# Attention solve: reload of the reversed M blocks with swapped columns, one wider join matmul per pair, and a new position for the first solve step among the projections and convolution taps

A Trainium2 kernel in raw Bass, reviewed for correctness before it was run.

## The reference

~~~python
import numpy as np
import jax
import jax.numpy as jnp
def _softmax(x, axis=-1):
    return jax.nn.softmax(x, axis=axis)
def _gelu(x):
    return jax.nn.gelu(x, approximate=True)
def _silu(x):
    return jax.nn.silu(x)
def _sigmoid(x):
    return jax.nn.sigmoid(x)
def _layernorm(x, axis=-1, eps=1e-05):
    m = jnp.mean(x, axis=axis, keepdims=True)
    v = jnp.var(x, axis=axis, keepdims=True)
    return (x - m) / jnp.sqrt(v + eps)
def _scatter_add(tgt, idx, src, axis=0):
    return tgt.at[idx].add(src)
def _segment_sum(src, seg, n):
    return jax.ops.segment_sum(src, seg, n)
kernel_name = 'mk_decoder_postln_d1_seqx_r4_0f22d7'
def setup_inputs(seed: int=0):
    np.random.seed(seed)
    _w = jnp.asarray
    def _rec_inputs():
        import jax
        import jax.numpy as jnp
        _rk = jax.random.key(seed)
        x = 0.0001212 + 1 * jax.random.normal(jax.random.fold_in(_rk, 1), (4, 512, 512), jnp.float32)
        _lenS = 512 - jax.random.randint(jax.random.fold_in(_rk, 7), (4,), 0, max(1, 512 // 4) + 1, jnp.int32)
        _lenS2 = 512 - jax.random.randint(jax.random.fold_in(_rk, 8), (4,), 0, max(1, 512 // 4) + 1, jnp.int32)
        _ctx_2048P = jax.random.normal(jax.random.fold_in(_rk, 11), (4, 16, 512), jnp.float32)
        _ctx_2048c = jax.random.dirichlet(jax.random.fold_in(_rk, 511), 0.3 * jnp.ones((16,), jnp.float32), (4, 512))
        _ctx_2048t = jnp.einsum('bsk,bkd->bsd', _ctx_2048c, _ctx_2048P)
        _ctx_2048t = _ctx_2048t * jax.lax.rsqrt(jnp.mean(jnp.square(_ctx_2048t)) + 1e-12) * 0.953939
        ctx_2048 = 0.000173663 + 1.0001 * (_ctx_2048t + 0.3 * jax.random.normal(jax.random.fold_in(_rk, 611), (4, 512, 512), jnp.float32))
        return (x, ctx_2048)
    x, ctx_2048 = _rec_inputs()
    def _L0_attn_setup():
        import jax, jax.numpy as jnp
        import numpy as np
        HIDDEN = 512
        HV, HK = (32, 16)
        DK, DV = (128, 128)
        KCONV = 4
        KEY_DIM = HK * DK
        VAL_DIM = HV * DV
        CONV_DIM = 2 * KEY_DIM + VAL_DIM
        EPS = 1e-06
        def _l2norm(x):
            return x / jnp.sqrt(jnp.sum(x * x, axis=-1, keepdims=True) + 1e-06)
        key = jax.random.key(seed)
        ks = jax.random.split(key, 9)
        B, S = (2, 256)
        def w(k, shape, sc=0.02):
            return jax.random.normal(k, shape, jnp.float32) * sc
        return {'hidden_states': jax.random.normal(ks[0], (B, S, HIDDEN), jnp.float32), 'conv_w': w(ks[1], (CONV_DIM, 1, KCONV), 0.1), 'w_qkv': w(ks[2], (HIDDEN, CONV_DIM)), 'w_z': w(ks[3], (HIDDEN, VAL_DIM)), 'w_b': w(ks[4], (HIDDEN, HV)), 'w_a': w(ks[5], (HIDDEN, HV)), 'w_out': w(ks[6], (VAL_DIM, HIDDEN)), 'dt_bias': jnp.ones((HV,), jnp.float32), 'A_log': jnp.log(jax.random.uniform(ks[7], (HV,), jnp.float32, 0.001, 16.0)), 'norm_w': jnp.ones((DV,), jnp.float32)}
    _L0_attn_all = _L0_attn_setup()
    _L0_attn_in = {k: v for k, v in _L0_attn_all.items() if k in ('conv_w', 'w_qkv', 'w_z', 'w_b', 'w_a', 'w_out', 'dt_bias', 'A_log', 'norm_w')}
    del _L0_attn_all
    def _L0_xattn_setup():
        import jax, jax.numpy as jnp
        import numpy as np
        B_DIM, T_DIM, C_DIM = (16, 256, 512)
        def _wkv(w, u, k, v):
            Bn, Tn, Cn = k.shape
            NEG_INF = jnp.float32(-1e+38)
            def step(carry, kv_t):
                p, q, o = carry
                kt, vt = kv_t
                no = jnp.maximum(o, u + kt)
                A = jnp.exp(o - no)
                E = jnp.exp(u + kt - no)
                y = (A * p + E * vt) / (A * q + E)
                no2 = jnp.maximum(w + o, kt)
                A2 = jnp.exp(w + o - no2)
                E2 = jnp.exp(kt - no2)
                return ((A2 * p + E2 * vt, A2 * q + E2, no2), y)
            init = (jnp.zeros((Bn, Cn), k.dtype), jnp.zeros((Bn, Cn), k.dtype), jnp.full((Bn, Cn), NEG_INF, k.dtype))
            kT = jnp.moveaxis(k, 1, 0)
            vT = jnp.moveaxis(v, 1, 0)
            _, yT = jax.lax.scan(step, init, (kT, vT))
            return jnp.moveaxis(yT, 0, 1)
        key = jax.random.key(seed)
        k1, k2, k3, k4 = jax.random.split(key, 4)
        w = -jnp.exp(jax.random.normal(k1, (C_DIM,), jnp.float32))
        u = jax.random.normal(k2, (C_DIM,), jnp.float32)
        k = jax.random.normal(k3, (B_DIM, T_DIM, C_DIM), jnp.float32)
        v = jax.random.normal(k4, (B_DIM, T_DIM, C_DIM), jnp.float32)
        return {'B': B_DIM, 'T': T_DIM, 'C': C_DIM, 'w': w, 'u': u, 'k': k, 'v': v}
    _L0_xattn_all = _L0_xattn_setup()
    _L0_xattn_in = {k: v for k, v in _L0_xattn_all.items() if k in ('w', 'u')}
    del _L0_xattn_all
    def _L0_ffn_setup():
        import jax, jax.numpy as jnp
        import numpy as np
        TOPK = 4
        key = jax.random.key(seed)
        k_x, k_a, k_b, k_w, k_bias = jax.random.split(key, 5)
        b, s, h, j, a, r = (4, 512, 512, 512, 64, 16)
        x = jax.random.normal(k_x, (b, s, h), dtype=jnp.float32)
        A = jax.random.normal(k_a, (a, r, h), dtype=jnp.float32) * 0.02
        B = jax.random.normal(k_b, (a, j, r), dtype=jnp.float32) * 0.02
        W = jax.random.normal(k_w, (j, h), dtype=jnp.float32) * 0.02
        bias = jax.random.normal(k_bias, (j,), dtype=jnp.float32) * 0.02
        return {'x': x, 'A': A, 'B': B, 'W': W, 'bias': bias}
    _L0_ffn_all = _L0_ffn_setup()
    _L0_ffn_in = {k: v for k, v in _L0_ffn_all.items() if k in ('A', 'B', 'W', 'bias')}
    del _L0_ffn_all
    return {'x': x, 'ctx_2048': ctx_2048, 'L0_attn_conv_w': _L0_attn_in['conv_w'], 'L0_attn_w_qkv': _L0_attn_in['w_qkv'], 'L0_attn_w_z': _L0_attn_in['w_z'], 'L0_attn_w_b': _L0_attn_in['w_b'], 'L0_attn_w_a': _L0_attn_in['w_a'], 'L0_attn_w_out': _L0_attn_in['w_out'], 'L0_attn_dt_bias': _L0_attn_in['dt_bias'], 'L0_attn_A_log': _L0_attn_in['A_log'], 'L0_attn_norm_w': _L0_attn_in['norm_w'], 'L0_xattn_w': _L0_xattn_in['w'], 'L0_xattn_u': _L0_xattn_in['u'], 'L0_ffn_A': _L0_ffn_in['A'], 'L0_ffn_B': _L0_ffn_in['B'], 'L0_ffn_W': _L0_ffn_in['W'], 'L0_ffn_bias': _L0_ffn_in['bias']}
def reference(x, ctx_2048, L0_attn_conv_w, L0_attn_w_qkv, L0_attn_w_z, L0_attn_w_b, L0_attn_w_a, L0_attn_w_out, L0_attn_dt_bias, L0_attn_A_log, L0_attn_norm_w, L0_xattn_w, L0_xattn_u, L0_ffn_A, L0_ffn_B, L0_ffn_W, L0_ffn_bias):
    import jax
    import jax.numpy as jnp
    def _L0_attn_ref(hidden_states, conv_w, w_qkv, w_z, w_b, w_a, w_out, dt_bias, A_log, norm_w):
        import jax, jax.numpy as jnp
        import numpy as np
        HIDDEN = 512
        HV, HK = (32, 16)
        DK, DV = (128, 128)
        KCONV = 4
        KEY_DIM = HK * DK
        VAL_DIM = HV * DV
        CONV_DIM = 2 * KEY_DIM + VAL_DIM
        EPS = 1e-06
        def _l2norm(x):
            return x / jnp.sqrt(jnp.sum(x * x, axis=-1, keepdims=True) + 1e-06)
        B, S, _ = hidden_states.shape
        mixed = hidden_states @ w_qkv
        z = (hidden_states @ w_z).reshape(B, S, HV, DV)
        b = hidden_states @ w_b
        a = hidden_states @ w_a
        x = mixed.transpose(0, 2, 1)
        y = jax.lax.conv_general_dilated(x, conv_w, window_strides=(1,), padding=[(KCONV - 1, 0)], dimension_numbers=('NCH', 'OIH', 'NCH'), feature_group_count=CONV_DIM)
        mixed = jax.nn.silu(y).transpose(0, 2, 1)
        q, k, v = jnp.split(mixed, [KEY_DIM, 2 * KEY_DIM], axis=-1)
        q = q.reshape(B, S, HK, DK)
        k = k.reshape(B, S, HK, DK)
        v = v.reshape(B, S, HV, DV)
        beta = jax.nn.sigmoid(b)
        g = -jnp.exp(A_log) * jax.nn.softplus(a + dt_bias)
        rep = HV // HK
        q = jnp.repeat(q, rep, axis=2)
        k = jnp.repeat(k, rep, axis=2)
        q = _l2norm(q) * DK ** (-0.5)
        k = _l2norm(k)
        qt = q.transpose(1, 0, 2, 3)
        kt = k.transpose(1, 0, 2, 3)
        vt = v.transpose(1, 0, 2, 3)
        gt = g.transpose(1, 0, 2)
        bt = beta.transpose(1, 0, 2)
        S0 = jnp.zeros((B, HV, DK, DV), jnp.float32)
        def step(Sm, inp):
            q_, k_, v_, g_, b_ = inp
            Sm = Sm * jnp.exp(g_)[..., None, None]
            kv = jnp.einsum('bhk,bhkv->bhv', k_, Sm)
            delta = (v_ - kv) * b_[..., None]
            Sm = Sm + jnp.einsum('bhk,bhv->bhkv', k_, delta)
            o = jnp.einsum('bhk,bhkv->bhv', q_, Sm)
            return (Sm, o)
        _, o = jax.lax.scan(step, S0, (qt, kt, vt, gt, bt))
        o = o.transpose(1, 0, 2, 3)
        og = o * jax.nn.silu(z)
        var = jnp.mean(og * og, axis=-1, keepdims=True)
        on = og * jax.lax.rsqrt(var + EPS) * norm_w
        return on.reshape(B, S, VAL_DIM) @ w_out
    def _L0_xattn_ref(B, T, C, w, u, k, v):
        import jax, jax.numpy as jnp
        import numpy as np
        B_DIM, T_DIM, C_DIM = (16, 256, 512)
        def _wkv(w, u, k, v):
            Bn, Tn, Cn = k.shape
            NEG_INF = jnp.float32(-1e+38)
            def step(carry, kv_t):
                p, q, o = carry
                kt, vt = kv_t
                no = jnp.maximum(o, u + kt)
                A = jnp.exp(o - no)
                E = jnp.exp(u + kt - no)
                y = (A * p + E * vt) / (A * q + E)
                no2 = jnp.maximum(w + o, kt)
                A2 = jnp.exp(w + o - no2)
                E2 = jnp.exp(kt - no2)
                return ((A2 * p + E2 * vt, A2 * q + E2, no2), y)
            init = (jnp.zeros((Bn, Cn), k.dtype), jnp.zeros((Bn, Cn), k.dtype), jnp.full((Bn, Cn), NEG_INF, k.dtype))
            kT = jnp.moveaxis(k, 1, 0)
            vT = jnp.moveaxis(v, 1, 0)
            _, yT = jax.lax.scan(step, init, (kT, vT))
            return jnp.moveaxis(yT, 0, 1)
        return _wkv(w, u, k, v)
    def _L0_ffn_ref(x, A, B, W, bias):
        import jax, jax.numpy as jnp
        import numpy as np
        TOPK = 4
        vecs = jnp.einsum('arh,bsh->bsar', A, x)
        arrows = jnp.linalg.norm(vecs, axis=-1)
        _, idx = jax.lax.top_k(arrows, TOPK)
        routes = jax.nn.one_hot(idx, arrows.shape[-1], dtype=x.dtype).sum(-2) / TOPK
        v = jnp.einsum('bsa,bsar->bsr', routes, vecs)
        delta = jnp.einsum('bsa,ajr,bsr->bsj', routes, B, v)
        base = jnp.einsum('bsh,jh->bsj', x, W) + bias
        return base + delta
    x = _layernorm(x + _L0_attn_ref(x, L0_attn_conv_w, L0_attn_w_qkv, L0_attn_w_z, L0_attn_w_b, L0_attn_w_a, L0_attn_w_out, L0_attn_dt_bias, L0_attn_A_log, L0_attn_norm_w), axis=-1)
    x = _layernorm(x + _L0_xattn_ref(4, 512, 512, L0_xattn_w, L0_xattn_u, x, ctx_2048), axis=-1)
    x = _layernorm(x + _L0_ffn_ref(x, L0_ffn_A, L0_ffn_B, L0_ffn_W, L0_ffn_bias), axis=-1)
    return x
_drawn_inputs = setup_inputs
def setup_inputs(seed=0):
    import zlib
    import numpy as np
    out = dict(_drawn_inputs(seed))
    spreads = {'L0_attn_dt_bias': (1.0, 0.6), 'L0_attn_norm_w': (1.0, 0.6)}
    factors = {'L0_attn_w_b': 5.26,
     'L0_attn_w_a': 8.0,
     'L0_attn_A_log': 3.801,
     'L0_ffn_A': 3.967,
     'L0_ffn_B': 3.341,
     'L0_ffn_bias': 3.176}
    for name, (base, spread) in spreads.items():
        noise = np.random.default_rng([zlib.crc32(name.encode()), seed]).standard_normal(out[name].shape)
        drawn = base * np.exp(spread * noise) if base else spread * noise
        out[name] = jnp.asarray(drawn.astype(out[name].dtype))
    for name, factor in factors.items():
        out[name] = (out[name] * factor).astype(out[name].dtype)
    return out
~~~

## The kernel before

This version passed the check below.

Parts that the change does not touch are left out, as marked.

~~~python
from contextlib import ExitStack
import numpy as np
import concourse.bass as bass
from concourse import mybir
F32 = mybir.dt.float32
F32R = mybir.dt.float32r
ALU = mybir.AluOpType
ACT = mybir.ActivationFunctionType
AXX = mybir.AxisListType.X
B, S, D = 4, 512, 512
HV, HK, DH = 32, 16, 128
HJ = HV // HK
C = 128
NC = S // C
KT = D // 128
TAPS = 4
NT = B * NC
NA, NR, TOPK = 64, 16, 4
AR = NA * NR
Q = 32
NS = HK * NC
DIAG = 16 * 128 + 16
UNIT = 8 * DIAG
STEPS = 18
EPS_NORM, EPS_LN = 1e-6, 1e-5
PAIRS = (("hi", "hi"), ("hi", "lo"), ("lo", "hi"))
TERMS = [(k, a, b) for k in range(KT) for a, b in PAIRS]
SETUP_SEMS = """d_first d_in d_w d_scratch xs_hi xs_lo zeroed rows_in exs w_plus ln gates cums betas tokens w_hi w_lo""".split()
ATTENTION_SEMS = """d_x d_w d_conv d_decay d_ends d_wout d_acc d_ends_out d_M d_N d_T d_Tc
# ... lines 30 to 33 left out
TAIL_SEMS = """d_wkv d_raw0 d_raw1 d_tables d_ctx0 d_ctx1 d_ctx2 d_ctx3 d_out0 d_out1 fills
# ... lines 35 to 39 left out
def decoder_kernel(nc, a, out):
    with ExitStack() as ctx:
        t, names = {}, []
        def sb(scope, name, *shape, dtype=F32):
            full = f"{name}_{len(names)}"
            names.append(full)
            t[name] = scope.enter_context(nc.sbuf_tensor(full, list(shape), dtype))
            return t[name]
        def sems(scope, wanted):
            return {n: scope.enter_context(nc.semaphore(f"{n}_{len(names)}")) for n in wanted}
        dram = lambda name, shape: nc.dram_tensor(name, shape, F32, kind="Internal").ap()
# ... lines 51 to 53 left out
        banks = [ctx.enter_context(nc.psum_tensor(f"bank{i}", [128, 512], F32)) for i in range(8)]
# ... lines 55 to 59 left out
        with ExitStack() as attn:
            for name, *shape in (("level", Q), ("tok", B, NC, 2 * HV), ("normw", 1), ("convw", 4, TAPS),
                                 ("U", 8, 128), ("Ut", 4, 128)):
                sb(attn, name, 128, *shape)
            sb(attn, "T64", 128, 4, 64)
            for name, size in (("N16", 272), ("T16", 272), ("prods", 512), ("W16", 64)):
                sb(attn, name, 64, size)
# ... lines 67 to 83 left out
            for name, *shape in (("kq0", B, 2, C), ("kq1", B, 2, C), ("sz0", B, HJ, DH), ("sz1", B, HJ, DH),
# ... lines 85 to 88 left out
                                 ("ends0", HJ, B), ("ends1", HJ, B),
                                 ("Tc", 8, Q), ("Uc", 8, Q), ("Xc", 8, Q), ("xf", 4, 64), ("Mt", 4, 128), ("S", B, HJ, DH), ("R", B, HJ, DH),
                                 ("Dl", B, HJ, DH), ("De", B, HJ, DH), ("O", B, HJ, DH),
                                 ("ss", 8), ("f", 8), ("ron", 8)):
# ... lines 93 to 104 left out
        for name, *shape in (("A_hi", KT, AR), ("A_lo", KT, AR), ("W_hi", KT, D), ("W_lo", KT, D), ("nw", KT),
                             *((f"x2{q}{i}", KT, C) for q in ("hi", "lo") for i in range(2))):
            sb(ctx, name, 128, *shape, dtype=F32R)
        for name, rows_, size, dtype in (("w_row", 1, D, F32), ("bias_row", 2, D, F32), ("ones", 2, S, F32),
# ... lines 109 to 113 left out
def setup(nc, a, t, banks, scratch, on):
    cum, yrow, ex, wr, lg, tiny, negA = (t[n] for n in ("cum", "yrow", "ex", "wr", "lg", "tiny", "negA"))
    chunks = lambda r: r[:].rearrange("p (n c) -> p n c", c=C)
    split = lambda part, c: t[f"xs_{part}"][:, c - 1] if c else t[f"x_{part}"][:]
    of_batch = lambda b: slice(b * HV, (b + 1) * HV)
    def sync(sp):
        def load(dst, src, sem):
            sp.dma_start(dst, src).then_inc(on[sem], 16)
        def save(c):
            for part in ("hi", "lo"):
                sp.wait_ge(on[f"xs_{part}"], c + 1)
                sp.dma_start(scratch[f"x_{part}"][c], split(part, c).rearrange("p k b t -> p (k b t)").bitcast(F32)).then_inc(on["d_scratch"], 16)
# ... lines 126 to 148 left out
    def gpsimd(pool):
# ... lines 150 to 153 left out
        pool.memset(t["mhalf"][:], -0.5)
        for name in ("U", "Ut", "T64", "T16"):
            pool.memset(t[name][:], 0.0).then_inc(on["zeroed"], 1)
        pool.wait_ge(on["zeroed"], 8)
# ... lines 158 to 175 left out
    def scalar(act):
        act.wait_ge(on["d_first"], 16 * (4 + 2 * B))
        for c in range(NC):
            act.activation(split("hi", c), t["xT"][:, c], ACT.Copy).then_inc(on["xs_hi"], 1)
        act.activation(negA[:], negA[:], ACT.Exp).then_inc(on["exs"], 1)
        act.wait_ge(on["d_w"], 16 * KT)
# ... lines 182 to 200 left out
    def vector(dve):
        def low(c):
            dve.wait_ge(on["xs_hi"], c + 1)
            dve.tensor_tensor(split("lo", c), t["xT"][:, c], split("hi", c), ALU.subtract).then_inc(on["xs_lo"], 1)
        for c in range(NC):
            low(c)
# ... lines 207 to 242 left out
def attention(nc, a, t, banks, scratch, on):
# ... lines 244 to 247 left out
    by2 = lambda ap: ap.rearrange("p (b j) -> p b j", j=HJ)
    rows = lambda q: slice(Q * q, Q * q + Q)
    lo, hi = slice(0, 64), slice(64, 128)
    below = t["level"][:].unsqueeze(1).broadcast_to([128, 8, Q])
    N16, T16, prods, W16 = (t[n] for n in ("N16", "T16", "prods", "W16"))
    diagonal = lambda x, n: x[:].rearrange("p (b e) -> p b e", e=17 * n)[:, :, 0:16 * n].rearrange("p b (r c) -> p b r c", c=16)
    M_units = scratch["M"][0:8 * UNIT].rearrange("(u x) -> u x", u=8)[:, 0:128 * 128].rearrange("u (s t) -> s u t", s=128)
    M_diagonal = lambda h: scratch["M"][h * DIAG:h * DIAG + 8 * UNIT].rearrange("(b x) -> b x", x=2 * DIAG)[:, 0:16 * 128].rearrange(
        "b (s t) -> b s t", t=128)[:, :, 0:16]
# ... lines 257 to 259 left out
    M8 = t["M"][:].rearrange("p b j s -> p (b j) s")
    Tc, Uc, Xc, T64, xf, St, R, Dl, De, O, Mt, Ut = (t[n] for n in ("Tc", "Uc", "Xc", "T64", "xf", "S", "R", "Dl", "De", "O", "Mt", "Ut"))
    at = lambda u, q: rows(q if u < 4 else 3 - q)
    halves = lambda u: (lo, hi) if u < 4 else (hi, lo)
    M_at = lambda u, here, cols: M8[here, u, cols] if u < 4 else Mt[here, u - 4, cols]
    by_pair = lambda bank: bank[:, 0:256].rearrange("p (i s) -> p i s", i=4)
    small = lambda s: t[f"small{s % 2}"]
# ... lines 267 to 273 left out
    grown = lambda s: 3 * (s // NC) + min(s % NC, 3)
    scaled = lambda s: 2 * (s // NC) + min(max(s % NC - 1, 0), 2)
    wout_raw = t["w_raw"][:, 0:HJ, 0:4].rearrange("p j q n -> p j (q n)")
    solve_bank = lambda n: banks[2 + n % 2]
    blocks8 = lambda bank: bank[:, 0:256].rearrange("p (u s) -> p u s", u=8)
    def sync(sp):
        def fetch_w(h):
            if h > 1:
                sp.wait_ge(on["w_lo"], 6 * (h - 1))
            sp.wait_ge(on["wout_lo"], HJ * h)
            for k in range(KT):
                sp.dma_start(t["w_raw"][:, k], a["w_proj"][h, :, k]).then_inc(on["d_w"], 16)
        def fetch_wout(h):
            if h:
                sp.wait_ge(on["w_lo"], 6 * h)
            for j in range(HJ):
                sp.dma_start(wout_raw[:, j], a["w_out"][h, :, j]).then_inc(on["d_wout"], 16)
        for r in range(-3, NS):
            s, p, n = r + 1, r + 2, r + 3
            if r == -3:
                for b in range(B):
                    sp.dma_start(scratch["ends"].rearrange("h (c b) -> h c b", b=B)[:, :, b], t["ends"][b * HV:(b + 1) * HV],
                                 allow_slow_non_contiguous=True).then_inc(on["d_ends_out"], 16)
            if 0 <= s < NS and s % NC == 0:
                fetch_wout(s // NC)
            if 0 <= p < NS and p % NC == 0:
                if p:
                    sp.wait_ge(on["tap"], 12 * p)
                sp.dma_start(t["convw"][:], a["conv_w"][p // NC]).then_inc(on["d_conv"], 16)
            if 0 <= s < NS:
                for half in range(2):
                    sp.wait_ge(on["M"], 2 * s + half + 1)
                    sp.dma_start(M_units[:, 4 * half:4 * half + 4], M8[:, 4 * half:4 * half + 4]).then_inc(on["d_M"], 16)
                sp.wait_ge(on["d_M"], 96 * s + 32)
                for h in range(2):
                    sp.dma_start(N16[32 * h:32 * h + 32, 0:256].rearrange("p (s t) -> p s t", t=16), M_diagonal(h)).then_inc(on["d_N"], 16)
                if s:
                    sp.wait_ge(on["XF"], s)
                for q in range(4):
                    sp.dma_start(Mt[rows(3 - q)], M_units[rows(q), 4:8]).then_inc(on["d_M"], 16)
            if 0 <= p < NS:
                if p:
                    sp.wait_ge(on["P"], 2 * p)
                sp.dma_start(t["E"][:].rearrange("p j b s -> p j (b s)"),
                             decay_rows[p % NC, p // NC].partition_broadcast(128)).then_inc(on["d_decay"], 16)
            if 0 <= s < NS:
                sp.wait_ge(on["base"], STEPS * (s + 1))
                for h in range(2):
                    sp.dma_start(T_diagonal(h), T16[32 * h:32 * h + 32, 0:256].rearrange("p (t s) -> p t s", s=16)).then_inc(on["d_T"], 16)
                sp.wait_ge(on["d_T"], 32 * (s + 1))
                if s:
                    sp.wait_ge(on["d_Tc"], 144 * s)
                sp.dma_start(Tc[:, 0:4], T_blocks[:, 0:4]).then_inc(on["d_Tc"], 16)
                for q in range(4):
                    sp.dma_start(Tc[rows(3 - q), 4:8], T_blocks[rows(q), 4:8]).then_inc(on["d_Tc"], 16)
            if 0 <= p < NS:
                if p >= 2:
                    sp.wait_ge(on["S_first"], 2 * ((p - 2) // NC + 1))
                    if scaled(p - 1):
                        sp.wait_ge(on["S_next"], 2 * scaled(p - 1))
                if p == 0:
                    sp.dma_start(t["acc"][:], a["x"].rearrange("b (c p) d -> p b c d", p=128)).then_inc(on["d_acc"], 16)
                    sp.wait_ge(on["d_ends_out"], 16 * B)
                sp.dma_start(two("ends", p)[:], ends_rows[p % NC, p // NC].partition_broadcast(128)).then_inc(on["d_ends"], 16)
            if 0 < n < NS:
                sp.wait_ge(on["z"], 2 * n)
                for part in ("hi", "lo"):
                    sp.dma_start(t[f"x_{part}"][:].rearrange("p k b t -> p (k b t)").bitcast(F32), scratch[f"x_{part}"][n % NC]).then_inc(on["d_x"], 16)
            if 0 <= r and n + 1 < NS and (n + 1) % NC == 0:
                fetch_w((n + 1) // NC)
            if 0 <= s < NS:
                sp.wait_ge(on["U_done"], s + 1)
                if s:
                    sp.wait_ge(on["TR"], 2 * s)
                for q in range(4):
                    sp.dma_start(t["U"][rows(q), 4:8], Ut[rows(3 - q)]).then_inc(on["d_Tc"], 16)
        sp.wait_ge(on["d_ends"], 16 * NS)
    def tensor(pe):
        def turn_kq(s):
            for k in range(2):
                if k == 0:
                    if s:
                        pe.wait_ge(on["xf"], s)
                    pe.wait_ge(on["silu"], 4 * s + 2)
                elif s:
                    pe.wait_ge(on["U_done"], s)
                for b in range(B):
                    mm = pe.transpose(solve_bank(k)[:, b * C:(b + 1) * C], two("kq", s)[:, b, k, :], eye)
                mm.then_inc(on["kq_turned"], 1)
        def gram(s):
            kq = two("kq", s)
            for half in range(2):
                b4 = solve_bank(half)[:].rearrange("p (b k s) -> p b k s", b=2, k=2)
                pe.wait_ge(on["squares"], 2 * s + half + 1)
                for i in range(2):
                    b = 2 * half + i
                    mm = pe.matmul(b4[:, i], lhsT=kq[:, b, 0, :], rhs=kq[:, b], start=True, stop=True)
                mm.then_inc(on["gram"], 1)
        def by_token(s):
            for j in range(HJ):
                pe.wait_ge(on["P"], 2 * s + j + 1)
                pe.wait_ge(on["silu"], 4 * s + 3 + j)
                for b in range(B):
                    mm = pe.transpose(solve_bank(j)[:, b * C:(b + 1) * C], t["conv"][:, HJ + j, b * C:(b + 1) * C], eye)
                mm.then_inc(on["v_turned"], 1)
        def x_part(s, n):
            x8 = blocks8(solve_bank(0))
            if n == 0:
                pe.wait_ge(on["d_M"], 96 * (s + 1))
                pe.wait_ge(on["d_Tc"], 144 * s + 80)
                pe.wait_ge(on["Vn"], 2 * s + 1)
                for u in range(8):
                    for q in range(4):
                        here = at(u, q)
                        mm = pe.matmul(x8[here, u], lhsT=M_at(u, here, rows(q)), rhs=Tc[here, u, :], start=True, stop=True)
            else:
                pe.wait_ge(on["Tc"], s + 1)
                for i in range(4):
                    for u in (i, i + 4):
                        for q in (0, 2):
                            here = at(u, q)
                            mm = pe.matmul(x8[at(u, q + 1), u], lhsT=M_at(u, here, rows(q + 1)), rhs=Tc[here, u, :], start=True, stop=True)
            mm.then_inc(on["X"], 1)
        def y_part(s, n):
            y8 = blocks8(solve_bank(1))
            pe.wait_ge(on["Xc"], 2 * s + n + 1)
            pe.wait_ge(on["Uc"], 2 * s + n + 1)
            if n == 0:
                pe.wait_ge(on["Vn"], 2 * s + 2)
                for u in range(8):
                    for q in range(4):
                        mm = pe.matmul(y8[rows(q), u], lhsT=Uc[rows(q), u, :], rhs=Xc[rows(q), u, :], start=True, stop=True)
            else:
                for i in range(4):
                    for u in (i, i + 4):
                        for q in (1, 3):
                            here = at(u, q)
                            mm = pe.matmul(y8[here, u], lhsT=Uc[here, u, :], rhs=Xc[here, u, :], start=True, stop=True)
            mm.then_inc(on["Y"], 1)
        def join_a(s):
            x64 = by_pair(solve_bank(0))
            pe.wait_ge(on["T64"], s + 1)
            for i in range(4):
                pe.matmul(x64[hi, i], lhsT=M8[lo, i, hi], rhs=T64[lo, i, :], start=True, stop=True)
                for q in (2, 3):
                    mm = pe.matmul(x64[at(i + 4, q), i], lhsT=Mt[hi, i, rows(q)], rhs=T64[hi, i, :], start=True, stop=True)
            mm.then_inc(on["XF"], 1)
        def join_b(s):
            u64, U = by_pair(solve_bank(1)), t["U"]
            pe.wait_ge(on["xf"], s + 1)
            pe.wait_ge(on["Y4_read"], s + 1)
            for i in range(4):
                pe.matmul(u64[lo, i], lhsT=xf[hi, i, :], rhs=U[hi, i, hi], start=True, stop=True)
                mm = pe.matmul(u64[hi, i], lhsT=xf[lo, i, :], rhs=Ut[lo, i, hi], start=True, stop=True)
            mm.then_inc(on["UF"], 1)
        def read(s):
            if s % NC == 0:
                return
            kq = two("kq", s)
            for half in range(2):
                pe.wait_ge(on["acc"], 4 * (s - 1) + half + 1)
                if half == 0:
                    pe.wait_ge(on["silu"], 4 * s + 2)
                    pe.wait_ge(on["S_first"], 2 * (s // NC + 1))
                    if s % NC > 1:
                        pe.wait_ge(on["S_next"], 2 * scaled(s))
                for i in range(2):
                    b = 2 * half + i
                    mm = pe.matmul(banks[4 + half][:, i * 256:(i + 1) * 256], lhsT=kq[:, b, 0, :], rhs=St[:, b], start=True, stop=True)
                mm.then_inc(on["KS"], 1)
            for half in range(2):
                pe.wait_ge(on["acc"], 4 * (s - 1) + half + 3)
                for i in range(2):
                    b = 2 * half + i
                    mm = pe.matmul(banks[6 + half][:, i * 256:(i + 1) * 256], lhsT=kq[:, b, 1, :], rhs=St[:, b], start=True, stop=True)
                mm.then_inc(on["QS"], 1)
        def delta(s):
            rhs, U = R if s % NC else two("Vn", s), t["U"]
            for half in range(2):
                if s % NC:
                    pe.wait_ge(on["R"], 2 * later(s) + half + 1)
                else:
                    if s:
                        pe.wait_ge(on["acc"], 4 * (s - 1) + half + 1)
# ... lines 458 to 461 left out
                for i in range(4):
                    u = 4 * half + i
                    mm = pe.matmul(banks[4 + half][:, i * C:(i + 1) * C], lhsT=U[:, u, :], rhs=rhs[:, u // HJ, u % HJ], start=True, stop=True)
                mm.then_inc(on["TR"], 1)
        def output(s):
            P = two("P", s)
            for half in range(2):
# ... lines 469 to 474 left out
                for i in range(4):
                    b, j = divmod(4 * half + i, HJ)
                    mm = pe.matmul(banks[6 + half][:, i * C:(i + 1) * C], lhsT=P[:, b, j], rhs=Dl[:, b, j], start=True, stop=True)
                mm.then_inc(on["PD"], 1)
        def update(s):
            if not grows(s):
                return
            for half in range(2):
                pe.wait_ge(on["De"], 2 * grown(s) + half + 1)
                pe.wait_ge(on["K_read"], grown(s) + 1)
                for i in range(2):
                    b = 2 * half + i
                    mm = pe.matmul(banks[4 + half][:, i * 256:(i + 1) * 256], lhsT=two("K", s)[:, b], rhs=De[:, b], start=True, stop=True)
                mm.then_inc(on["SD"], 1)
        def turn(s, j):
# ... lines 490 to 494 left out
        def out(s, b, j):
            if b < 2 and j == 0:
                if s % NC == 0:
                    pe.wait_ge(on["S_first"], 2 * (s // NC) + b + 1)
                elif grows(s):
                    pe.wait_ge(on["S_next"], 2 * scaled(s) + b + 1)
                else:
                    pe.wait_ge(on["Dl"], 2 * s + b + 1)
            pe.wait_ge(on["onT_lo"], 2 * s + (2 if b >= 2 else j + 1))
            pe.wait_ge(on["wout_lo"], HJ * (s // NC) + j + 1)
            for i, (p, q) in enumerate(PAIRS):
# ... lines 506 to 509 left out
        def project(s, j):
# ... lines 511 to 521 left out
            mm.then_inc(on["proj"], 1)
        def gate(s, b, terms=range(len(TERMS))):
            half, i = divmod(b, 2)
            if i == 0:
                pe.wait_ge(on["y"], 4 * s + 3 + half)
            if b == 0 and s >= NC:
                pe.wait_ge(on["w_lo"], 6 * (s // NC))
            for n in terms:
                k, p, q = TERMS[n]
                mm = pe.matmul(banks[half][:, i * 256:(i + 1) * 256], lhsT=t[f"x_{p}"][:, k, b, :], rhs=t[f"w_{q}"][:, k, 4:6, :],
                               start=n == 0, stop=n == len(TERMS) - 1)
            if i == 1 and n == len(TERMS) - 1:
                mm.then_inc(on["z"], 1)
        for r in range(-2, NS):
            state, solve, ahead = r >= 0, 0 <= r + 1 < NS, r + 2 < NS
            if solve:
                turn_kq(r + 1)
            if state:
                read(r)
            if ahead and r % NC == 0:
                project(r + 2, 0)
            if solve:
                gram(r + 1)
            if ahead and r % NC:
                project(r + 2, 0)
            if state:
                delta(r)
            if solve:
                by_token(r + 1)
            if ahead:
                project(r + 2, 1)
            if state:
                output(r)
                update(r)
            if ahead:
                project(r + 2, 2)
                project(r + 2, 3)
                gate(r + 2, 0)
                gate(r + 2, 1)
                gate(r + 2, 2)
            if solve:
                x_part(r + 1, 0)
            if ahead:
                gate(r + 2, 3, range(0, 6))
            if state:
                turn(r, 0)
            if solve:
                y_part(r + 1, 0)
            if ahead:
                gate(r + 2, 3, range(6, 12))
            if state:
                turn(r, 1)
            if solve:
                x_part(r + 1, 1)
            if state:
                out(r, 0, 0)
                out(r, 1, 0)
            if solve:
                y_part(r + 1, 1)
            if state:
                out(r, 0, 1)
                out(r, 1, 1)
            if solve:
                join_a(r + 1)
            if state:
                out(r, 2, 0)
                out(r, 2, 1)
            if solve:
                join_b(r + 1)
            if state:
                out(r, 3, 0)
                out(r, 3, 1)
    def scalar(act):
        def lengths_kq(s):
            K = two("K", s)
            for k in range(2):
# ... lines 598 to 620 left out
        def place(s):
# ... lines 622 to 624 left out
            for q in range(4):
                act.activation(Ut[rows(3 - q), :, rows(q)], Uc[rows(3 - q), 4:8], ACT.Copy)
        def join_a(s):
            act.wait_ge(on["XF"], s + 1)
# ... lines 629 to 631 left out
        def join_b(s):
            act.wait_ge(on["UF"], s + 1)
            act.activation(t["U"][lo, 0:4, hi], by_pair(solve_bank(1))[lo], ACT.Copy)
            act.activation(Ut[hi, :, hi], by_pair(solve_bank(1))[hi], ACT.Copy).then_inc(on["U_done"], 1)
        def read(s):
            if s % NC == 0:
# ... lines 638 to 721 left out
        def silu(s, j):
            kq, y3 = two("kq", s), t["conv"][:, j].rearrange("p (b t) -> p b t", b=B)
            act.wait_ge(on["tap"], 12 * s + 3 * j + 3)
            if j < 2:
# ... lines 726 to 729 left out
                dst = kq[:, :, 1 - j, :]
            else:
                dst = y3
            act.activation(dst, y3, ACT.Silu).then_inc(on["silu"], 1)
        def gate(s, half):
            act.wait_ge(on["z"], 2 * s + half + 1)
            if s >= 2:
# ... lines 737 to 739 left out
        def split(s, j):
            if s and s % NC == 0:
                if j < 4:
                    act.wait_ge(on["proj"], 4 * (s - 1) + j + 1)
                else:
                    act.wait_ge(on["z"], 2 * s)
                act.wait_ge(on["d_w"], 16 * KT * (s // NC))
                act.activation(t["w_hi"][:, :, j], t["w_raw"][:, :, j], ACT.Copy).then_inc(on["w_hi"], 1)
        for r in range(-3, NS):
            state, solve, ahead, fresh = r >= 0, 0 <= r + 1 < NS, 0 <= r + 2 < NS, r + 3 < NS
            if solve:
                lengths_kq(r + 1)
            if state:
                read(r)
            if ahead:
                project(r + 2, 0)
            if state:
                delta(r)
            if solve:
                by_token(r + 1)
            if ahead:
                project(r + 2, 1)
            if state:
                update(r)
                if r % NC == 0:
                    split_wout(r // NC, 0)
                    split_wout(r // NC, 1)
            if ahead:
                silu(r + 2, 0)
                split(r + 2, 4)
                split(r + 2, 5)
            if fresh:
                split(r + 3, 0)
                split(r + 3, 1)
            if ahead:
                project(r + 2, 2)
            if state:
                lengths(r)
            if r == NS - 2:
                norm1(0)
            if ahead:
                project(r + 2, 3)
            if fresh:
                split(r + 3, 2)
            if ahead:
                gate(r + 2, 0)
                silu(r + 2, 1)
            if state:
                normed(r)
            if ahead:
                silu(r + 2, 2)
            if state:
                turn(r)
            if r == NS - 1:
                norm1(1)
                norm1(2)
            if ahead:
                gate(r + 2, 1)
            if fresh:
                split(r + 3, 3)
            if solve:
                place(r + 1)
                join_a(r + 1)
            if ahead:
                silu(r + 2, 3)
            if solve:
                join_b(r + 1)
    def vector(dve):
# ... lines 808 to 858 left out
        def base(s):
# ... lines 860 to 875 left out
            for m, first in ((4, 6), (8, 14)):
                count = 8 // m
                N2m, T2m = diagonal(N16, 2 * m), diagonal(T16, 2 * m)
                up, down = slice(0, m), slice(m, 2 * m)
                wide = lambda ap, at: ap.unsqueeze(at).broadcast_to([64, m, m, m])
                terms = lambda b: prods[:, b * m ** 3:(b + 1) * m ** 3].rearrange("p (i j k) -> p i j k", i=m, j=m)
                W = lambda b: W16[:, b * m * m:(b + 1) * m * m].rearrange("p (i j) -> p i j", i=m)
# ... lines 883 to 886 left out
                for b in range(count):
                    done(first + b + 1)
                    dve.tensor_reduce(W(b), terms(b), AXX, ALU.add, negate=True).then_inc(on["base"], 1)
                for b in range(count):
                    done(first + count + b + 1)
# ... lines 892 to 896 left out
        def turn_T(s, n):
            if n == 0:
                dve.wait_ge(on["d_Tc"], 144 * s + 80)
                if s:
                    dve.wait_ge(on["xf"], s)
            else:
                dve.wait_ge(on["Tc"], s + 1)
            dve.transpose(Uc[:], Tc[:]).then_inc(on["Uc"], 1)
        def x_part(s, n):
            x8 = blocks8(solve_bank(0))
            dve.wait_ge(on["X"], 2 * s + n + 1)
            if n == 0:
                op = dve.tensor_tensor(Xc[:], x8, below, ALU.mult)
            else:
                op = dve.tensor_scalar(Xc[:], x8, -1.0, None, ALU.mult)
            op.then_inc(on["Xc"], 1)
        def y_part(s, n):
# ... lines 914 to 922 left out
            for q in range(4):
                dve.tensor_copy(T64[rows(q), :, q % 2 * Q:q % 2 * Q + Q], Tc[rows(q), q // 2 * 4:q // 2 * 4 + 4])
            dve.wait_ge(on["Y"], 2 * s + 2)
            dve.tensor_copy(T64[rows(1), :, 0:Q], y8[rows(1), 0:4])
            dve.tensor_copy(T64[rows(2), :, Q:2 * Q], y8[rows(2), 4:8]).then_inc(on["T64"], 1)
            dve.wait_ge(on["Uc"], 2 * s + 2)
            if s:
                dve.wait_ge(on["TR"], 2 * s)
                dve.wait_ge(on["d_Tc"], 144 * s)
            for q in range(4):
                dve.tensor_copy(U[rows(q), 0:4, rows(q)], Uc[rows(q), 0:4])
            for q in (0, 2):
                dve.transpose(U[rows(q), 0:4, rows(q + 1)], y8[rows(q + 1), 0:4])
                op = dve.transpose(Ut[rows(3 - q), :, rows(q + 1)], y8[rows(2 - q), 4:8])
            op.then_inc(on["Y4_read"], 1)
        def output(s):
            for half in range(2):
# ... lines 940 to 943 left out
                if s % NC:
# ... lines 945 to 948 left out
                    dve.tensor_tensor(o2, o2, z2, ALU.mult).then_inc(on["og"], 1)
                else:
                    dve.wait_ge(on["z_read"], 2 * s + 2)
                    if s:
# ... lines 953 to 979 left out
        def out(s, b):
# ... lines 981 to 983 left out
            dve.tensor_tensor(t["acc"][:, b, s % NC, :], banks[4 + b][:], t["acc"][:, b, s % NC, :], ALU.add).then_inc(on["acc"], 1)
        def taps(s, j, which=range(TAPS - 1)):
            xb, y3 = t["xb"][:, j], t["conv"][:, j].rearrange("p (b t) -> p b t", b=B)
            for i in which:
                n = 12 * s + 3 * j + i
                if i == 0:
                    dve.wait_ge(on["y"], 4 * s + j + 1)
                else:
                    dve.wait_ge(on["tap"], n)
                dve.scalar_tensor_tensor(out=y3, in0=xb[:, :, i:i + C], scalar=t["convw"][:, j, i:i + 1], in1=y3,
# ... lines 994 to 1004 left out
                dve.bn_stats(st[:, b, 2:8], t["acc"][:, b, c]).then_inc(on["ln_stats"], 1)
            for b in range(B):
                dve.wait_ge(on["ln_stats"], 10 * c + b + 1)
                dve.bn_aggr(st[:, b, 0:2], st[:, b, 2:8]).then_inc(on["ln_stats"], 1)
            dve.wait_ge(on["ln_stats"], 10 * c + 8)
            dve.tensor_scalar(st[:, :, 8], st[:, :, 1], EPS_LN, None, ALU.add).then_inc(on["ln_stats"], 1)
            dve.tensor_scalar(st[:, :, 10], st[:, :, 0], -1.0, None, ALU.mult).then_inc(on["ln_stats"], 1)
        for r in range(-2, NS):
            state, solve, ahead = r >= 0, 0 <= r + 1 < NS, 0 <= r + 2 < NS
            if state:
                read(r)
            if solve:
                gram(r + 1)
            if ahead:
                taps(r + 2, 0)
            if r == NS - 2:
                norm1(0)
            if solve:
                base(r + 1)
            if r == NS - 2:
                norm1(1)
            if state:
                output(r)
                update(r)
            early = TAPS - 1 if r % NC in (0, NC - 1) else 1
            if ahead:
                taps(r + 2, 1, range(early))
            if r == NS - 1:
                norm1(2)
            if state:
                factors(r)
            if ahead:
                taps(r + 2, 1, range(early, TAPS - 1))
                taps(r + 2, 2)
            if solve:
                turn_T(r + 1, 0)
                x_part(r + 1, 0)
            if ahead:
                taps(r + 2, 3, (0,))
            if solve:
                y_part(r + 1, 0)
            if state:
                turn(r, 0)
            if solve:
                turn_T(r + 1, 1)
                x_part(r + 1, 1)
            if state:
                turn(r, 1)
            if solve:
                y_part(r + 1, 1)
            if state:
                out(r, 0)
            if ahead:
                taps(r + 2, 3, (1, 2))
            if state:
                out(r, 1)
            if ahead:
                decays(r + 2)
            if state:
                out(r, 2)
                out(r, 3)
    def gpsimd(pool):
        def gram(s):
            pool.wait_ge(on["n2"], s + 1)
            if s >= 2:
                pool.wait_ge(on["Vn"], 2 * (s - 2) + 2)
            pool.tensor_tensor(nk(s), n2(s)[:, 0:4], t["half"][:, 0:4], ALU.pow).then_inc(on["nk"], 1)
        def split_wout(h, j):
            if h:
                pool.wait_ge(on["out_proj"], 4 * NC * h)
            pool.wait_ge(on["wout_hi"], HJ * h + j + 1)
            pool.tensor_tensor(t["wout_lo"][:, j], wout_raw[:, j], t["wout_hi"][:, j], ALU.subtract).then_inc(on["wout_lo"], 1)
# ... lines 1077 to 1081 left out
        def before(s, j):
# ... lines 1083 to 1086 left out
            if s % NC == 0:
                pool.memset(xb[:, :, 0:TAPS - 1], 0.0).then_inc(on["halo"], 1)
            else:
                pool.tensor_copy(xb[:, :, 0:TAPS - 1], halo).then_inc(on["halo"], 1)
        def after(s, j):
# ... lines 1092 to 1105 left out
        for r in range(-3, NS):
            state, solve, ahead, fresh = r >= 0, 0 <= r + 1 < NS, 0 <= r + 2 < NS, r + 3 < NS
            if solve:
                gram(r + 1)
            if ahead:
                before(r + 2, 0)
                after(r + 2, 0)
# ... lines 1113 to 1121 left out
            if fresh:
                split(r + 3, 0)
                split(r + 3, 1)
            if ahead:
                after(r + 2, 2)
                after(r + 2, 3)
# ... lines 1128 to 1143 left out
def tail(nc, a, t, banks, out, on):
# ... lines 1145 to 1147 left out
    mhalf = t["mhalf"][:, 0:1]
    prev, now = slice(0, S), slice(1, S + 1)
    two = lambda name, i: t[f"{name}{i % 2}"]
    by_arrow = lambda ap: ap.rearrange("p (a r) -> p a r", a=NA)
    by_rank = lambda ap: ap.rearrange("p (r a) -> p r a", a=NA)
    tokens = lambda i: t["acc"][:, i // NC, i % NC, :]
    column = lambda name, i: t[name][:, i % KT:i % KT + 1]
    part = lambda k: slice(k * 128, (k + 1) * 128)
    joined = lambda i: banks[6 + i % 2]
    mixed = lambda i: t[f"y{(i // KT) % 2}_{i % KT}"]
# ... lines 1158 to 1191 left out
    def tensor(pe):
        def by_time(i):
# ... lines 1194 to 1196 left out
            if i:
                pe.wait_ge(on["E2"], i)
            pe.matmul(banks[0][:], lhsT=t["nw_row"][:, part(i % KT)], rhs=t["tpos"][:], start=True, stop=True)
            for c in range(NC):
                mm = pe.matmul(banks[0][:, part(c)], lhsT=t["acc"][:, i // KT, c, part(i % KT)], rhs=eye, start=False,
                               stop=True, skip_group_check=True)
            mm.then_inc(on["kk"], 1)
        def by_token(i):
# ... lines 1205 to 1266 left out
    def scalar(act):
# ... lines 1268 to 1291 left out
        def squares(i, h):
            s = slice(h * 512, (h + 1) * 512)
            act.wait_ge(on["arrows"], 2 * i + h + 1)
            if i >= 2:
# ... lines 1296 to 1340 left out
    def vector(dve):
# ... lines 1342 to 1369 left out
        def bias():
            lo = t["bias_row"]
            dve.wait_ge(on["bias_hi"], 1)
            dve.tensor_tensor(lo[:], lo[:], t["bias_hi"][:].bitcast(F32), ALU.subtract).then_inc(on["bias_lo"], 1)
            dve.wait_ge(on["bias_lo"], 1)
            dve.tensor_scalar(lo[:], lo[:], eye[0:2, 1:2], None, ALU.mult).then_inc(on["bias_lo"], 1)
            dve.wait_ge(on["bias_lo"], 2)
            dve.scalar_tensor_tensor(out=t["bias_2"][:], in0=t["bias_hi"][:].bitcast(F32), scalar=eye[0:2, 0:1], in1=lo[:], op0=ALU.mult,
# ... lines 1378 to 1551 left out
def kernel(x, ctx_2048, L0_attn_conv_w, L0_attn_w_qkv, L0_attn_w_z, L0_attn_w_b, L0_attn_w_a, L0_attn_w_out,
# ... lines 1553 to 1569 left out
    arrays = {
# ... lines 1571 to 1575 left out
        "eye4": np.tile(np.eye(128, dtype=np.float32)[:, None, :], (1, 4, 1)), "level": level,
# ... lines 1577 to 1579 left out
        "iota": np.tile(np.arange(NA, dtype=np.float32)[None, :], (128, 1)),
# ... lines 1581 to 1583 left out
    for name, v in arrays.items():
        arrays[name] = v = arr(v)
        args[name] = nc.dram_tensor(f"in_{name}", v.shape, F32, kind="ExternalInput").ap()
    out = nc.dram_tensor("out_y", (B, S, D), F32, kind="ExternalOutput").ap()
# ... lines 1588 to 1591 left out
~~~

## The change

The upper four units keep M in `Mt` with their 32-row groups reversed. The reload now also swaps the last two 32-column groups of the half that the 64-wide join reads, so that one matmul with 64 output partitions replaces two with 32. The blocks `Mt[lo, :, 0:64]`, which no matmul reads, are no longer loaded, and the counts on `d_M` follow the new number of transfers. On the tensor engine the first solve product is issued before the third gate projection, and on the vector engine the third channel's taps run after that product has been read, which shortens the solve's serial chain.

~~~diff
--- before.py
+++ after.py
@@ -303,15 +303,19 @@
             if 0 <= s < NS:
                 for half in range(2):
                     sp.wait_ge(on["M"], 2 * s + half + 1)
                     sp.dma_start(M_units[:, 4 * half:4 * half + 4], M8[:, 4 * half:4 * half + 4]).then_inc(on["d_M"], 16)
-                sp.wait_ge(on["d_M"], 96 * s + 32)
+                sp.wait_ge(on["d_M"], 160 * s + 32)
                 for h in range(2):
                     sp.dma_start(N16[32 * h:32 * h + 32, 0:256].rearrange("p (s t) -> p s t", t=16), M_diagonal(h)).then_inc(on["d_N"], 16)
                 if s:
                     sp.wait_ge(on["XF"], s)
                 for q in range(4):
-                    sp.dma_start(Mt[rows(3 - q)], M_units[rows(q), 4:8]).then_inc(on["d_M"], 16)
+                    own = slice(0, 64) if q < 2 else slice(64, 128)
+                    sp.dma_start(Mt[rows(3 - q), :, own], M_units[rows(q), 4:8, own]).then_inc(on["d_M"], 16)
+                for q in range(2):
+                    for k in (2, 3):
+                        sp.dma_start(Mt[rows(3 - q), :, rows(5 - k)], M_units[rows(q), 4:8, rows(k)]).then_inc(on["d_M"], 16)
             if 0 <= p < NS:
                 if p:
                     sp.wait_ge(on["P"], 2 * p)
                 sp.dma_start(t["E"][:].rearrange("p j b s -> p j (b s)"),
@@ -378,9 +382,9 @@
                 mm.then_inc(on["v_turned"], 1)
         def x_part(s, n):
             x8 = blocks8(solve_bank(0))
             if n == 0:
-                pe.wait_ge(on["d_M"], 96 * (s + 1))
+                pe.wait_ge(on["d_M"], 160 * (s + 1))
                 pe.wait_ge(on["d_Tc"], 144 * s + 80)
                 pe.wait_ge(on["Vn"], 2 * s + 1)
                 for u in range(8):
                     for q in range(4):
@@ -414,10 +418,9 @@
             x64 = by_pair(solve_bank(0))
             pe.wait_ge(on["T64"], s + 1)
             for i in range(4):
                 pe.matmul(x64[hi, i], lhsT=M8[lo, i, hi], rhs=T64[lo, i, :], start=True, stop=True)
-                for q in (2, 3):
-                    mm = pe.matmul(x64[at(i + 4, q), i], lhsT=Mt[hi, i, rows(q)], rhs=T64[hi, i, :], start=True, stop=True)
+                mm = pe.matmul(x64[lo, i], lhsT=Mt[hi, i, hi], rhs=T64[hi, i, :], start=True, stop=True)
             mm.then_inc(on["XF"], 1)
         def join_b(s):
             u64, U = by_pair(solve_bank(1)), t["U"]
             pe.wait_ge(on["xf"], s + 1)
@@ -557,11 +560,12 @@
                 project(r + 2, 2)
                 project(r + 2, 3)
                 gate(r + 2, 0)
                 gate(r + 2, 1)
+            if solve:
+                x_part(r + 1, 0)
+            if ahead:
                 gate(r + 2, 2)
-            if solve:
-                x_part(r + 1, 0)
             if ahead:
                 gate(r + 2, 3, range(0, 6))
             if state:
                 turn(r, 0)
@@ -1034,13 +1038,13 @@
             if state:
                 factors(r)
             if ahead:
                 taps(r + 2, 1, range(early, TAPS - 1))
-                taps(r + 2, 2)
             if solve:
                 turn_T(r + 1, 0)
                 x_part(r + 1, 0)
             if ahead:
+                taps(r + 2, 2)
                 taps(r + 2, 3, (0,))
             if solve:
                 y_part(r + 1, 0)
             if state:
~~~

## The check

The check is the build for the chip, then a run in the instruction-level simulator with its race detector on. The run must end, and the outputs must be finite and agree with the reference within bounds. The ways it can end:

A. it passes
B. a data race: two accesses to the same memory (SBUF, PSUM or DRAM) that nothing orders, a PSUM bank conflict among them
C. a semaphore race: a wait that different increments can meet, or an increment or clear that is not ordered with a wait and can change what the wait sees
D. deadlock or hang: instructions wait on each other for ever, whether the build finds the cycle, the simulator stops, or the run times out
E. NaN or inf turns up in an output or on the way
F. wrong values: finite, but they differ from the reference by more than the check allows
G. a read of memory that was never written or still holds another tile's data, or an access out of bounds
H. the build refuses the kernel: no space, an operand or instruction that the hardware rules do not allow, or a check of the builder such as low-precision accumulation
I. the chip stops the program with an error

## The review, before the run

**Counts on `d_M`.** Each step s issues two stores of M, four `own` loads and 2×2 swapped loads. That is 10 transfers, or 160.
- After the stores the value is `160 * s + 32`, and after all loads it is `160 * (s + 1)`. Both waits say so.
- The largest value is 160·64 = 10240, close to the 9216 that `d_Tc` already reaches.
- A leftover `96 * s` wait in an elided line would be too weak. The visible waits, one on sync and one on tensor, were both updated.

**Columns of `Mt`.** Partitions `rows(3 - q)` hold M rows of group q.
- For q = 0, 1 (upper partitions), columns 0:64 are loaded unchanged. `rows(5 - k)` puts M column group 2 in slot 3 and group 3 in slot 2.
- For q = 2, 3 (lower partitions), only columns 64:128 are loaded, unchanged.

**Readers of `Mt`.**
- `x_part` n = 0 reads `Mt[rows(3-q), :, rows(q)]`. The pairs (partition group, column group) are (3,0), (2,1), (1,2) and (0,3). All are loaded and none is swapped.
- `x_part` n = 1 reads (3,1) and (1,3). Both are loaded and unswapped.
- `join_a` reads `Mt[hi, i, hi]`. Old: output group 0 came from M columns 3 and output group 1 from M columns 2. New: output group 0 takes slot 2, which holds M columns 3, and group 1 takes slot 3, which holds M columns 2. The result is identical.
- `Mt[lo, :, 0:64]` is now never written, and no matmul shown reads it.

**Matmul legality.** K = 64 from partition 64, 64 output columns and output at partition 0 is the shape `join_b` already uses for `u64[lo, i]`. Outputs to `x64[hi]` and `x64[lo]` lie in different quadrants, and every product has `start=True, stop=True`, so no accumulation crosses. `mm` is still the last product issued, so `XF` covers the whole join.

**Reuse of `Mt` and the DRAM scratch.** The loads follow `sp.wait_ge(on["XF"], s)`, so the previous join has finished reading. The eight destinations are disjoint. The next store of M waits on `M`. M for s+1 comes from a gram that the tensor engine issues after `x_part(s, 0)`, which waited for all 160.

**Tensor reorder.** `x_part(r + 1, 0)` writes bank 2, and `gate(r + 2, 2)` writes bank 1.
- Losing the earlier `y` wait ahead of `x_part` opens nothing. Bank 2's last reader is covered by `pe.wait_ge(on["Vn"], 2 * s + 1)`, and the operands by `d_M` and `d_Tc`.
- Gate 2 increments nothing, so nothing that `x_part` awaits can need it.

**Vector reorder.** This place deserves the least trust. `taps(r + 2, 2)` now waits behind `X`, and scalar's `silu(r + 2, 2)` waits for those taps.
- Of the work for step r + 2, tensor issues only the projections and gates 0 and 1 before `x_part`. Gate 0 needs `y` 4s+3, which scalar's `project(r + 2, 2)` precedes, well before `silu(r + 2, 2)`.
- `Vn` comes from the by-token stage earlier in the iteration.
- `d_Tc` 144s+80 is issued by sync after `base(r + 1)`, before its `z` wait. The `tap` wait on sync asks only for taps of step r+1.
- On gpsimd, `after(r + 2, 2)` might wait for the taps. It is directly followed by `after(r + 2, 3)`, whose taps already came after the vector `x_part`. Work needed for gate 0 therefore could not sit behind that pair.
- The `tap` increments keep the order j = 0, 1, 2, 3, so the indices 12s+3j+i still match.
- `Uc` is guarded by `xf`, and `Xc` by `X`, since tensor's earlier `y_part` precedes it.

**Edges.** At r = −2 there is no solve and at r ≥ NS−2 no ahead work. The split conditions give the same calls as before.

**Numerics.** The same fp32 products are summed over the same K.

Chances: A 88%, B 3%, C 2%, D 3%, E 0.5%, F 2%, G 0.5%, H 1%, I 0%.
Forecast: A

## The result

The version passed the check. It also gave the right result on a Trainium2 chip.

## Which parts matter

Each of these was run through the same check:

- the change without its part at lines 307 to 307 (from `sp.wait_ge(on["d_M"], 96 * s + 32)`) of the kernel before: failed with a data race ("RaceCondition: Single-core race (core 0) / READ(M_scratch) without proper synchronization with prior op WRITE(M_scratch) that updates d_M_73 to 176, but this READ only waited on d_M_73 >= 160. Both are SDMA packets (numbered per (queue, engine) ring, over the whole run, in the order their producers registered them): prior is packets on HWDGE queue of SP (qSPDynamicHW) engines 0,1,2,3,4,5,6,7,8,9,10,11,12,13,14,15 (#70 on engine 0); current is packets on HWDGE queue of SP (qSPDynamicHW) engines 0,1,2,3,4,5,6,7,8,9,10,11,12,13,14,15 (#72 on engine 0): the ")
- the change without its part at lines 313 to 313 (from `sp.dma_start(Mt[rows(3 - q)], M_units[rows(q), 4:8]).then_inc(on["d_M"`) of the kernel before: deadlocked ("DeadlockException: Deadlock detected! / simulate(): machine quiescent with 22 timeline(s) still parked — deadlock: /   core 0 I-14717: parked on SemWait { wait: SyncWait { sync_type: semaphore, id: 157, ant_name: Some("X_73"), wait_mode: sem_ge_imm, wait_value: Some(1), wait_reg: None }, receive_overhead_ns: 7 }")
- the change without its part at lines 418 to 419 (from `for q in (2, 3):`) of the kernel before: gave wrong values ("output 0 (4, 512, 512): relative error 5.208e-02 (under 2e-2 is asked for); farthest at (3, 477, 423): -1.769080400466919 for -2.5198099613189697")

## Why

**The count on `d_M`.** Each step s issues two stores of M, four `own` loads and four swapped loads, which is 10 transfers or 160.
- When sync reaches `sp.wait_ge(on["d_M"], 160 * s + 32)`, that value is the total of everything issued so far. It can be met only when all of it has landed, both stores included.
- Tensor's `pe.wait_ge(on["d_M"], 160 * (s + 1))` asks for the total after the loads. The next store is held by `sp.wait_ge(on["M"], 2 * s + half + 1)`, so no later transfer can fill the count early.

The run with `96 * s + 32` kept shows the slip. At s = 1 that asks for 128, which step 0's 160 already meets. The report names a write of `M_scratch` that takes the semaphore to 176. That is 160 + 16, the first store of step 1. The `N16` load then reads DRAM that the store may not have written. The report says the read had waited for 160, not 128. This fits order inherited from tensor's wait for 160 through `M`, but the report does not give that path.

**The number of transfers.** With the old load line kept, a step issues 32 + 64 = 96.
- At s = 0 tensor stands at `pe.wait_ge(on["d_M"], 160 * (s + 1))`, before the products of `x_part(0, 0)` and before its `mm.then_inc(on["X"], 1)`.
- Sync has issued all its `d_M` transfers for that step, and its next store needs M of step 1. Tensor's `gram(1)`, from which M of step 1 would come, lies after `x_part(0, 0)` in tensor's order.
- Of the 22 parked timelines, the one the message prints waits for `X` ≥ 1, the value vector's `dve.wait_ge(on["X"], 2 * s + n + 1)` asks at s = 0, n = 0.

**The swapped columns.** `Mt[rows(3 - q)]` holds row group q of M. For q = 0 and 1, `rows(5 - k)` puts column group 2 in slot 3 and group 3 in slot 2.
- The wide product `mm = pe.matmul(x64[lo, i], lhsT=Mt[hi, i, hi], ...)` sends slot 2 to output group 0 and slot 3 to group 1. So group 0 gets M's columns 3, as the old `at(i + 4, q)` gave.
- The run that kept the two old matmuls on the new layout reversed those groups for units 4 to 7. It gave a relative error of 5.208e-02, against the 2e-2 asked for.

**The other readers of `Mt`.** `x_part` n = 0 reads (partition group, column group) pairs (3,0), (2,1), (1,2) and (0,3). For n = 1 it reads (3,1) and (1,3). All are loaded unswapped by `own`. `Mt[lo, :, 0:64]` is no longer loaded by any line shown. A matmul's read of memory that was never written or still holds another tile's data would fail the check, and the check passed, so no matmul read it in this run.

**Reuse of `Mt`.** The loads follow `sp.wait_ge(on["XF"], s)`. The wide matmul for the last pair is the last product that `join_a` issues, so `XF` still marks the end of the join's reads.

**The two moves.** On tensor, `x_part(r + 1, 0)` now precedes `gate(r + 2, 2)`. It writes bank 2 and the gate writes bank 1. Its own waits on `d_M`, `d_Tc` and `Vn` stand inside it.

On vector, `taps(r + 2, 2)` now follows the wait on `X`. Of the work for step r + 2, tensor issues the projections and gates 0 and 1 before `x_part`. Gate 0 waits for `y` ≥ 4s + 3. Scalar's `project(r + 2, 2)` and `project(r + 2, 3)` stand before `silu(r + 2, 2)`, the call that needs those taps. No circle closes in the order shown.

**Not settled.** Neither move was run alone or left out. A run that kept only tensor's `96 * (s + 1)` was not run. Parts of the producers of `y`, `M` and `Vn` are left out, so for them the pass is the evidence.

## On a chip

The Trainium2 run gave the right result, so the 64-column product, the moved `x_part` and taps, and the smaller loads hold there at least once. A simulator pass alone leaves open how the chip times several transfers in flight on `d_M`. The Trainium skill's "DMA: Bandwidth & Descriptors" says that completion is not FIFO per issuing engine and that an intermediate count does not tell which bytes have landed, and here both waits ask for the full total issued.

## The review in hindsight

The forecast was right. Three steps decided it, and the three runs with a part left out bear out each one. They are the count of 10 transfers per step against `160 * s + 32` and `160 * (s + 1)`, the demand that tensor's wait match the number of loads, and the mapping of slots 2 and 3, which hold M's column groups 3 and 2, to output groups 0 and 1 in `join_a`.

The review said that a leftover `96 * s` wait would be too weak. The race report shows exactly that, for the read of `M_scratch` after a store.

One link is thinner than the rest. For the vector move, the review placed the producers of `y` and `Vn` by the order of calls, since parts of their bodies are left out. The pass agrees, but neither move was tested apart.

## What to carry to other kernels

When the number of transfers per step on a shared semaphore changes, recompute every wait on it, both the total and the value in the middle of the step. Too low a wait ended here in a race, and too few transfers ended in a deadlock. When a load permutes columns, change the consumer in the same step, and check every other reader's block against what is still loaded and still unpermuted. The old consumer on the new layout gave finite, wrong numbers.
